# A change to a kernel

A Trainium2 kernel in raw Bass for eight cores. Each change is traced through the code before it is run; then its result is given, and at the end why.

## The inputs

From the reference program:

~~~python
kernel_name = 'mk_recurrent_d1_jaxref_1024_37c899'
~~~

The reference program's inputs, by name, type and shape, before any split over the cores:

~~~text
L0_attn_input_sequence: float32 [8, 2048, 1024]
L0_attn_steps_raw: float32 [256]
L0_attn_G_raw: float32 [256]
L0_attn_A_raw: float32 [256]
L0_attn_B_mat: float32 [256, 1024, 2]
L0_attn_C_mat: float32 [1024, 256, 2]
L0_attn_D_vec: float32 [1024]
L0_ffn_gate_w: float32 [16, 1024]
L0_ffn_gate_bias: float32 [16]
L0_ffn_gate_proj: float32 [16, 1408, 1024]
L0_ffn_up_proj: float32 [16, 1408, 1024]
L0_ffn_down_proj: float32 [16, 1024, 1408]
L0_ffn_shared_gate_w: float32 [2816, 1024]
L0_ffn_shared_up_w: float32 [2816, 1024]
L0_ffn_shared_down_w: float32 [1024, 2816]
~~~

## The kernel

This version passes the check below. Parts that the changes do not touch are left out, as marked.

~~~python
import numpy as np
import ml_dtypes
from contextlib import ExitStack
import concourse.bass as bass
import concourse.mybir as mybir
from concourse.bass_utils import run_bass_kernel_spmd
F32 = mybir.dt.float32
BF16 = mybir.dt.bfloat16
I32 = mybir.dt.int32
AF = mybir.ActivationFunctionType
ALU = mybir.AluOpType
AX = mybir.AxisListType
H = 1024
# ... lines 14 to 21 left out
IC = 11
NO = 18
K = 4
N0 = 8
NR = 47
N1 = N0 + NR
NST = N1 + 8
M0, M1, MT = 2 * N0, 2 * N1, 2 * NST
# ... lines 30 to 37 stand in the diff
FAR = 4000
CF = {}
_o = 0
for _nm, _w in (("ident", 128), ("tril", 128), ("gwT", 128), ("bias", 16),
                ("prm", 6), ("iota", NR), ("iok", 16), ("l16", 256),
# ... lines 43 to 46 left out
SMALL = ("steps", "Sv", "rS", "alpha", "m12", "m21", "m22", "ap2", "det", "beta",
         "rbeta", "n11", "n12", "n21", "n22", "sig2", "s1", "s2", "gr", "ar")
NP = 6
DL = 1
# ... lines 51 to 53 left out
WS = 8
NTI = M1 - M0
SIDE = 4
SIDE2 = 12
def build_nc():
    nc = bass.Bass("TRN2", target_bir_lowering=False)
    x_d = nc.dram_tensor("x", [L, H], F32, kind="ExternalInput")
    out_d = nc.dram_tensor("out", [L, H], F32, kind="ExternalOutput")
    bT_d = nc.dram_tensor("bT", [H, 2 * P], F32, kind="ExternalInput")
# ... lines 63 to 74 stand in the diff
    def sem(name):
        return es.enter_context(nc.semaphore(name))
# ... lines 77 to 79 left out
    def at(name, cols, dt, off):
        return nc.alloc_sbuf_tensor_at(name, [128, cols], dt, offset=off)
# ... lines 82 to 89 left out
        def put(self, name, cols, dt):
            return at(name, cols, dt, self.take(cols * size[dt]))
    R = Region(BASE, TOP)
    wset = R.put("wset", S, BF16)
# ... lines 94 to 96 left out
    xgT = [R.put(f"xgT{i}", 2 * H, BF16) for i in range(2)]
# ... lines 98 to 107 left out
    prm = {nm: R.put("p_" + nm, 2, F32) for nm in SMALL}
    zre = R.put("zre", 4, F32)
    zim = R.put("zim", 4, F32)
    q4 = [R.put(f"q4_{i}", 4, F32) for i in range(4)]
# ... lines 112 to 114 left out
    xl1 = R.put("xl1", 4, F32)
# ... lines 116 to 120 left out
    tril = cf[:, CF["tril"]:CF["tril"] + 128]
    identb = cb[:, 0:128]
    before = cb[:, 128:256]
    onesb = cb[:, 256:384]
    iotab = cb[:, 384:512]
# ... lines 126 to 132 stand in the diff
    K22 = R.put("K22", 256, F32)
    G0 = R.pos
    G = [R.put(f"G{m}", 512, F32) for m in range(4)]
    bu_in = R.put("bu_in", 512, F32)
    xts = R.put("xts", H, BF16)
    s_o = R.put("s_o", H, BF16)
# ... lines 139 to 143 left out
    wcm = at("wcm", 1024, F32, G0 + 8192 + 2048)
# ... lines 145 to 183 left out
    sg = [RF.put(f"sg{i}", H, F32) for i in range(2)]
    ysb = [ysb0] + [at(f"ysb{1 + i}", H, F32, SG0 + 4096 * (i - 1)) for i in range(3)]
# ... lines 186 to 189 left out
    ps_y = [psum(f"ps_y{i}", 512, F32) for i in range(2)]
    ps_t = psum("ps_t", 1024, BF16)
    ps_s = psum("ps_s", 512, F32)
    ps_ln = [[ps_g[0], ps_g[1]], [ps_u[0], ps_u[1]]]
# ... lines 194 to 201 stand in the diff
    s_xt = [sem(f"s_xt{i}") for i in range(4)]
    s_xg = [sem(f"s_xg{i}") for i in range(4)]
# ... lines 204 to 214 left out
    s_pv = sem("s_pv")
    s_pa = sem("s_pa")
# ... lines 217 to 226 left out
    s_score = sem("s_score")
# ... lines 228 to 237 left out
    s_wev = sem("s_wev")
    s_tr = sem("s_tr")
    s_ev = sem("s_ev")
    s_gu = sem("s_gu")
    s_sil = sem("s_sil")
    s_m = sem("s_m")
    s_d = sem("s_d")
    s_yev = sem("s_yev")
# ... lines 246 to 249 left out
    s_recv = sem("s_recv")
    s_x2f = sem("s_x2f")
    s_x2b = sem("s_x2b")
    s_yc = sem("s_yc")
# ... lines 254 to 258 left out
            return None
        return r // 2, 3 * (r % 2) + place
# ... lines 261 to 267 stand in the diff
        return s_ld[b], 16 * NSUB[b] * (min(n, N1) - N0 + 1)
    def x_landed(m):
        routed = [i for i in range(m % 4, m + 1, 4) if M0 <= i < M1]
        if M0 <= m < M1:
# ... lines 272 to 275 left out
    with nc.Block() as block:
        @block.sync
        def _(sync):
# ... lines 279 to 287 left out
            def load_x(m, tt):
                sync.wait_ge(s_xst[tt % 2], 16 * (tt // 2 + 1))
                if m >= 4:
                    sync.wait_ge(s_tr, m - 3)
                sync.dma_start(out=xt[m % 4][:, :],
                               in_=xn_d[tt * 128:(tt + 1) * 128, :]
                               ).then_inc(s_xt[m % 4], 16)
            def store_y(m):
                sync.wait_ge(s_yev, half(m, 1) + 1)
# ... lines 297 to 315 left out
            for m in range(4):
                load_x(m, m)
            for n in range(NST + DL):
# ... lines 319 to 326 stand in the diff
                        out=Dbc[:, :], in_=bass.AP(dvec_d, 0, [[0, 128], [1, H]])
                    ).then_inc(s_dld, 16)
                for t in range(2):
                    if n < N0:
# ... lines 331 to 335 left out
                ci = r // 2
                if r % 2 == 0 and 0 <= ci <= NCH + 1:
                    if 2 <= ci:
                        sync.wait_ge(s_recv, 5 * (ci - 1))
                        sync.dma_start(out=sdr_d[(ci - 2) * 128:(ci - 1) * 128, :],
                                       in_=s_o[:, :]).then_inc(s_sst, 16)
                    if ci < NCH:
# ... lines 343 to 345 left out
                        else:
                            sync.wait_ge(s_G, ci)
# ... lines 348 to 354 left out
                nd = n - DL
# ... lines 356 to 358 left out
                if n == N1:
                    sync.wait_ge(s_sst, 16 * NCH)
                    sync.wait_ge(s_wc, 1)
                    sync.wait_ge(*y_stored(M1 - 1))
# ... lines 363 to 382 left out
            sync.wait_ge(s_out[1], 128)
        @block.gpsimd
# ... lines 385 to 391 stand in the diff
                        in_=w_d[b][j][0:128, :]).then_inc(s_w0[b], 16)
            gpsimd.dma_start(
                out=B_bf.ap().rearrange("p (h c) -> p h c", h=HC),
                in_=bT_d.ap().rearrange("(h p) c -> p h c", p=128)).then_inc(s_bld, 16)
            last_row = gpsimd.to_reg(NO * 128 - 1)
            def gather(m):
                gpsimd.wait_ge(s_tr, m - 3)
                gpsimd.indirect_dma_start(
                    out=xt[m % 4][:, :], out_offset=None, in_=xn_d[:, :],
                    in_offset=bass.IndirectOffsetOnAxis(
                        ap=idx_tok[:, m - M0:m - M0 + 1], axis=0)
                ).then_inc(s_xg[m % 4], 16)
            gpsimd.wait_ge(s_idx, 1)
            gather(M0)
            gather(M0 + 1)
            def load_block(n, b):
# ... lines 408 to 414 stand in the diff
                        gpsimd.dma_start(out=dst, in_=w_d[b][j][17 * 128:, :]
                                         ).then_inc(s_ld[b], 16)
                        continue
                    gpsimd.indirect_dma_start(
                        out=dst, out_offset=None, in_=w_d[b][j][:, :],
                        in_offset=bass.IndirectOffsetOnAxis(
                            ap=ldidx[:, n - N0:n - N0 + 1], axis=0),
                        bounds_check=last_row, oob_is_err=False
                    ).then_inc(s_ld[b], 16)
            for n in range(N0, N1 + 1 + DL):
                if n <= N1:
# ... lines 426 to 431 stand in the diff
                        if m < M1:
                            gather(m)
                    load_block(n, 2)
                if n == WS + 2:
# ... lines 436 to 440 left out
            for m in range(M1 - 4, M1):
                gpsimd.wait_ge(*y_stored(m))
            for t in range(16):
                if t >= 2:
                    gpsimd.wait_ge(s_yc, half(t - 2, 1) + 1)
# ... lines 446 to 452 left out
        def _(tensor):
# ... lines 454 to 464 left out
            for tt in range(NTT):
                tensor.wait_ge(s_xn, tt + 1)
                for rnd in range(2):
                    if tt >= 2:
                        tensor.wait_ge((s_le0, s_le1)[rnd], tt - 1)
                    for q in range(4):
                        c0 = (rnd * 4 + q) * 128
# ... lines 472 to 478 left out
            def turn_x(m):
                tensor.wait_ge(*x_landed(m))
                if m > 0:
                    tensor.wait_ge(s_ev, m)
# ... lines 483 to 485 left out
                t.then_inc(s_tr, 1)
            def gate_up(n, j):
# ... lines 488 to 495 stand in the diff
                    for m, ps in ((0, ps_g), (1, ps_u)):
                        for hc in range(HC):
                            o = CO[c] + (2 * hc + m) * CW[c] + (2 * (j % 2) + q) * 128
                            ins = tensor.matmul(
                                ps[k % 2][:, q * 256:(q + 1) * 256],
                                wset[:, o:o + 128],
# ... lines 502 to 527 stand in the diff
                if k == 0:
                    tensor.wait_ge(s_G, ci + 1)
                    if ci == 0:
                        tensor.wait_ge(s_wev, 2)
                if k == 3:
                    tensor.wait_ge(s_x2b, ci + 1)
                    if ci == 0:
                        tensor.wait_ge(s_cld, 16)
                if ci > 0 or k > 0:
                    tensor.wait_ge(s_recv, 5 * ci + k)
# ... lines 538 to 547 stand in the diff
                    else:
                        c0 = ct * H + (k - 3) * 512
                        t = tensor.matmul(ps_s[:, :], x2b[:, cs],
                                          C_bf[:, c0:c0 + 512],
                                          start=(ct == 0), stop=(ct == 3))
                t.then_inc(s_rec, 1)
            def place(n, i):
                if n < N0 and i < 2:
# ... lines 556 to 582 left out
                elif n in (TS, TS + 1):
                    tensor.wait_ge(s_hot, n - TS + 1)
                    tensor.wait_ge(s_bue, 2 * n + 2)
                    for q in range(32):
                        t = tensor.matmul(
                            ps_s[:, 0:2 * NTI], rowh[:, q * 128:(q + 1) * 128],
# ... lines 589 to 591 left out
                elif n in (WS, WS + 1) and i == 2:
                    tensor.wait_ge(s_wc, 1)
# ... lines 594 to 600 stand in the diff
                    t.then_inc(s_wt, 1)
                elif rec_stage(n, i):
# ... lines 603 to 607 left out
            for n in range(NST + DL):
                if n < NST:
                    gate_up(n, 0)
# ... lines 611 to 622 stand in the diff
                    gate_up(n, 3)
                    place(n, 0)
# ... lines 625 to 627 left out
        @block.scalar
        def _(scalar):
# ... lines 630 to 641 stand in the diff
                    scalar.wait_ge(s_sq, tt - 1)
                scalar.activation(junk[tt % 2][:, :], xs[tt][:, :],
                                  AF.Square, accum_out=ssq[:, tt:tt + 1]
                                  ).then_inc(s_sq, 1)
            def deviation(g):
                scalar.wait_ge(s_var, g + 1)
                scalar.activation(rstd[:, 2 * g:2 * g + 2], ssq[:, 2 * g:2 * g + 2],
                                  AF.Sqrt, bias=eps[:, :]).then_inc(s_sd, 1)
# ... lines 650 to 652 left out
            for tt in range(NTT):
# ... lines 654 to 656 left out
                scalar.activation(xnb[tt % 2][:, :], xs[tt][:, :],
                                  AF.Copy).then_inc(s_xnb, 1)
# ... lines 659 to 662 left out
                scalar.wait_ge(s_lt, 2 * tt + 2)
                if tt >= 2:
# ... lines 665 to 670 stand in the diff
            def silu(n, j):
                k, w = pair(n, j), 512 if j < 5 else 256
                scalar.wait_ge(s_gu, k + 1)
                if k >= 2:
                    scalar.wait_ge(s_m, k - 1)
                scalar.activation(sil[k % 2][:, 0:w], ps_g[k % 2][:, 0:w],
                                  AF.Silu).then_inc(s_sil, 1)
            def out_y(m, h):
# ... lines 679 to 686 stand in the diff
                    scalar.wait_ge(s_bust, 16 * m)
                scalar.activation(bu_sb[:, :], ps_s[:, :], AF.Copy).then_inc(s_bue, 1)
            def out_gate(t):
                scalar.wait_ge(s_yc, half(t, 1) + 1)
                scalar.activation(sg[t % 2][:, :], acc[t % 2][:, :],
                                  AF.Silu).then_inc(s_fs, 1)
            def out_x2(n):
                for i in range(3):
                    st = rec_stage(n, i)
                    if st and st[1] == 2:
                        ci = st[0]
                        scalar.wait_ge(s_x2f, ci + 1)
                        if ci > 0:
                            scalar.wait_ge(s_rec, 5 * ci)
                        scalar.activation(x2b[:, 0:256], G[0][:, 0:256], AF.Copy)
                        scalar.activation(x2b[:, 256:512], G[0][:, 256:512], AF.Copy,
                                          scale=-1.0).then_inc(s_x2b, 1)
            for n in range(NST + DL):
                nd = n - DL
                if n < NST:
                    silu(n, 0)
# ... lines 708 to 717 stand in the diff
                if n < NST:
                    silu(n, 2)
                if nd >= N1:
                    out_gate(2 * (nd - N1) + 1)
                if n < NST:
                    silu(n, 3)
                    if n < N0:
# ... lines 725 to 730 left out
        def _(vector):
            n_dve = 0
            def done(ins):
                nonlocal n_dve
                n_dve += 1
                ins.then_inc(s_dve, 1)
                vector.wait_ge(s_dve, n_dve)
            p_ = {nm: prm[nm][:, :] for nm in SMALL}
            s1, s2 = p_["s1"], p_["s2"]
            vector.memset(eps[:, :], 1e-5)
            vector.memset(S1[0][:, :], 0.0)
            vector.memset(S2[0][:, :], 0.0)
# ... lines 743 to 788 stand in the diff
            def variance(g, t):
                done(t)
                cs = slice(2 * g, 2 * g + 2)
                done(vector.tensor_scalar_mul(mean[:, cs], mean[:, cs], 1.0 / H))
                done(vector.tensor_mul(rstd[:, cs], mean[:, cs], mean[:, cs]))
                vector.wait_ge(s_sq, 2 * g + 2)
                vector.scalar_tensor_tensor(ssq[:, cs], ssq[:, cs], 1.0 / H, rstd[:, cs],
                                            ALU.mult, ALU.subtract).then_inc(s_var, 1)
            def norm(tt):
                if tt % 2 == 0:
                    cs = slice(tt, tt + 2)
# ... lines 800 to 807 left out
            for tt in range(NTT):
# ... lines 809 to 815 left out
                if tt >= 2:
# ... lines 817 to 822 stand in the diff
                return t.ap().rearrange("p (a b) -> p a b", b=n)
            def v1(t):
                return t.ap().rearrange("p (a o) -> p a o", o=1)
            def bc_in(t, cols, n):
                return bass.AP(t, 0, [[cols, 128], [1, cols], [0, n]])
            def bc_c(nm, reps, n):
                return bass.AP(cf, CF[nm], [[NCF, 128], [0, reps], [1, n]])
# ... lines 830 to 843 left out
            def routing():
                vector.wait_ge(s_score, 1)
# ... lines 846 to 890 left out
            def places():
# ... lines 892 to 894 left out
                vector.tensor_copy(slot[:, :], ps_s[:, 0:256]).then_inc(s_prev, 1)
# ... lines 896 to 952 left out
            def take_tokens(g):
                vector.wait_ge(s_tok, g + 1)
                if g == 0:
                    vector.tensor_copy(toks[:, :], ps_s[:, 0:2 * NTI]).then_inc(s_toke, 1)
                    return
                vector.wait_ge(s_toke, 1)
                vector.tensor_add(toks[:, :], toks[:, :],
                                  ps_s[:, 0:2 * NTI]).then_inc(s_toke, 1)
                vector.wait_ge(s_toke, 2)
                vector.scalar_tensor_tensor(
                    idx_tok[:, :], toks[:, NTI:2 * NTI], 128.0, toks[:, 0:NTI],
                    ALU.mult, ALU.add).then_inc(s_idx, 1)
            def loads():
# ... lines 966 to 979 left out
                done(vector.tensor_scalar(row, cnt, 128.0,
                                          cf[:, CF["pcol"]:CF["pcol"] + 1],
                                          ALU.mult, ALU.add))
# ... lines 983 to 990 left out
            def pq(t, row, c0, rows, n):
# ... lines 992 to 997 stand in the diff
                done(vector.memset(pq(Pq, 0, 0, 4, 1), 1.0))
                yield
                done(vector.memset(pq(Qq, 0, 0, 4, 1), 0.0))
                yield
                zr, zi = v1(zre), v1(zim)
                done(vector.tensor_copy(pq(Pq, 0, 1, 4, 1), zr))
                yield
                done(vector.tensor_copy(pq(Qq, 0, 1, 4, 1), zi))
# ... lines 1006 to 1008 left out
                while c < 129:
# ... lines 1010 to 1020 left out
                    d1, d2 = dd(dA, n, 4), dd(dB, n, 4)
# ... lines 1022 to 1036 left out
                d1, d2 = dd(dA, 128, 2), dd(dB, 128, 2)
# ... lines 1038 to 1052 left out
                for mi in range(4):
# ... lines 1054 to 1056 left out
                    done(vector.tensor_tensor(d1, base, c2("n11" if mi < 2 else "n21", 128),
                                              ALU.mult))
                    yield
                    done(vector.tensor_tensor(d2, base, c2("n12" if mi < 2 else "n22", 128),
                                              ALU.mult))
                    yield
                    dm = d1 if mi < 2 else d2
# ... lines 1064 to 1067 left out
                    yield
                    done(vector.tensor_tensor(d1, d1, c2("m21", 128), ALU.mult))
# ... lines 1070 to 1103 stand in the diff
            def r4(t, cols, a, b, c, o=0):
                return bass.AP(t, o, [[cols, 128], [a, 2], [b, 2], [c, 128]])
            def g4(t):
                return r4(t, 512, 256, 128, 1)
            def make_G(ci):
# ... lines 1109 to 1122 stand in the diff
                if k == 5:
                    if ci + 1 < NCH:
                        make_G(ci + 1)
                    return
                a, b = S1[ci % 2], S2[ci % 2]
                an, bn = S1[1 - ci % 2], S2[1 - ci % 2]
# ... lines 1129 to 1143 stand in the diff
                elif k == 2:
                    vector.tensor_tensor(g4(G[1]), r4(Qq, 516, 0, 129, 1),
                                         g4(ps_s), ALU.mult).then_inc(s_recv, 1)
                    done(vector.tensor_tensor(g4(G[2]), r4(K21, 256, 0, 128, 1),
                                              r4(a, 4, 2, 1, 0), ALU.mult))
                    vector.wait_ge(s_recv, 5 * ci + 3)
                    done(vector.tensor_add(G[0][:, :], G[0][:, :], G[1][:, :]))
                    done(vector.tensor_tensor(g4(G[1]), r4(K22, 256, 0, 128, 1),
                                              r4(b, 4, 2, 1, 0), ALU.mult))
                    done(vector.tensor_add(G[0][:, :], G[0][:, :], G[2][:, :]))
                    vector.tensor_add(G[0][:, :], G[0][:, :],
                                      G[1][:, :]).then_inc(s_x2f, 1)
# ... lines 1156 to 1160 left out
                    vector.wait_ge(s_x2f, ci + 1)
                    done(vector.tensor_copy(
                        v1(bn), bass.AP(G[0], 127, [[512, 128], [128, 4], [1, 1]])))
                else:
                    h = k - 3
                    hs = slice(h * 512, (h + 1) * 512)
                    if h == 0:
                        vector.wait_ge(s_xtsld, 16 * (ci + 1))
                        if ci == 0:
                            vector.wait_ge(s_dld, 16)
                        else:
                            vector.wait_ge(s_sst, 16 * ci)
                    else:
                        vector.wait_ge(s_recv, 5 * ci + k)
                    done(vector.tensor_mul(G[3][:, :], xts[:, hs], Dbc[:, hs]))
                    vector.wait_ge(s_rec, 5 * ci + k + 1)
                    vector.tensor_add(s_o[:, hs], G[3][:, :],
                                      ps_s[:, :]).then_inc(s_recv, 1)
# ... lines 1179 to 1186 left out
            def add_shared(t):
                for h in range(2):
                    hs = slice(h * 512, (h + 1) * 512)
                    vector.wait_ge(s_d, half(M1 + t, h) + 1)
                    vector.tensor_add(acc[t % 2][:, hs], acc[t % 2][:, hs],
                                      ps_y[h][:, :]).then_inc(s_yc, 1)
# ... lines 1193 to 1230 left out
            def beside_down(n):
# ... lines 1232 to 1235 left out
                elif n == TS:
                    rest(later)
                    take_tokens(0)
                    some(second, SIDE2)
                elif n == TS + 1:
                    rest(second)
                    take_tokens(1)
                elif n < WS:
                    some(powers, SIDE2)
# ... lines 1245 to 1252 stand in the diff
                elif rec_stage(n, 2):
                    recur(*rec_stage(n, 2))
# ... lines 1255 to 1257 left out
            for n in range(NST + DL):
                e = 2 * (n - DL - N1)
                for j in range(NP):
                    if j == 2:
                        if n > 0:
                            beside_down(n - 1)
# ... lines 1264 to 1276 stand in the diff
                            add_shared(e + 1)
                    if n < NST:
# ... lines 1279 to 1288 left out
def kernel(L0_attn_input_sequence, L0_attn_steps_raw, L0_attn_G_raw,
# ... lines 1290 to 1305 left out
    sd = np.asarray(L0_ffn_shared_down_w, f32).reshape(H, 2, I_E).transpose(1, 0, 2)
    d_all = np.concatenate([sd[0:1], np.asarray(L0_ffn_down_proj, f32),
                            sd[1:2]]).transpose(0, 2, 1)
    ws = {}
    c0 = 0
    for b, w in enumerate(CW + (H,)):
        if b < 3:
            gu = np.stack([g_all[:, :, c0:c0 + w], u_all[:, :, c0:c0 + w]], axis=2)
# ... lines 1314 to 1323 stand in the diff
        cf[:, CF[nm]:CF[nm] + a.shape[-1]] = a
    p = np.arange(128)
    const("ident", np.eye(128))
    const("tril", np.triu(np.ones((128, 128))))
    const("gwT", gate_w.T.reshape(HC, 128, 16).transpose(1, 0, 2).reshape(128, 128))
    const("bias", np.asarray(L0_ffn_gate_bias, f32).reshape(1, 16))
    const("prm", np.concatenate(
        [np.asarray(a, f32).reshape(2, 128).T
# ... lines 1332 to 1339 left out
    cb = np.concatenate([np.eye(128), np.triu(np.ones((128, 128)), 1),
                         np.ones((128, 128)), np.tile(p[None], (128, 1))],
# ... lines 1342 to 1350 left out
~~~

## The check

Each version is built for the chip and then run in the instruction-level simulator with its race detector on. The run must end, and the outputs must be finite and agree with the reference within bounds. A version can fail by a data race, a semaphore race, a deadlock, NaN or inf, wrong values, a read of memory that it has not written, or a refusal by the build. The simulator fills memory that was never written with NaN and refuses most reads of bytes that still belong to an earlier tile.

## Change 1, to the kernel above

~~~diff
--- before.py
+++ after.py
@@ -30,8 +30,8 @@
 CW = (512, 512, 384)
 CIC = (4, 4, 3)
 CO = (0, 8192, 16384)
-WDO = 22528
-BLK = ((0, 8192), (8192, 8192), (16384, 6144), (22528, 11264))
+WDO = (22528, 28160)
+BLK = ((0, 8192), (8192, 8192), (16384, 6144), (22528, 5632), (28160, 5632))
 S = 33792
 SUB = [[(o, min(2048, n - o)) for o in range(0, n, 2048)] for _, n in BLK]
 NSUB = [len(_s) for _s in SUB]
@@ -63,12 +63,13 @@
     cT_d = nc.dram_tensor("cT", [2 * P, H], F32, kind="ExternalInput")
     dvec_d = nc.dram_tensor("dvec", [1, H], F32, kind="ExternalInput")
     w_d = [[nc.dram_tensor(f"w{b}_{j}", [NO * 128, n], F32, kind="ExternalInput")
-            for j, (_, n) in enumerate(SUB[b])] for b in range(4)]
+            for j, (_, n) in enumerate(SUB[b])] for b in range(5)]
     cf_d = nc.dram_tensor("cf", [128, NCF], F32, kind="ExternalInput")
     cb_d = nc.dram_tensor("cb", [128, 512], BF16, kind="ExternalInput")
     xn_d = nc.dram_tensor("xn", [L, H], BF16, kind="Internal")
     bu_d = nc.dram_tensor("bu", [L, 2 * P], F32, kind="Internal")
     sdr_d = nc.dram_tensor("s", [L, H], BF16, kind="Internal")
+    xT_d = nc.dram_tensor("xT", [N0 * 128, 2 * H], BF16, kind="Internal")
     y0_d = nc.dram_tensor("y0", [L, H], F32, kind="Internal")
     ys_d = nc.dram_tensor("ys", [NR * 256, H], F32, kind="Internal")
     es = ExitStack()
@@ -126,7 +127,7 @@
     U0 = R.pos
     C_bf = R.put("C_bf", 4 * H, BF16)
     Dbc = R.put("Dbc", H, F32)
-    W = R.put("W", 4 * 256, F32)
+    W = R.put("W", 3 * 256, F32)
     Pq = R.put("Pq", 4 * 129, F32)
     Qq = R.put("Qq", 4 * 129, F32)
     K21 = R.put("K21", 256, F32)
@@ -194,8 +195,10 @@
     s_cst = sem("s_cst")
     s_x = [sem(f"s_x{i}") for i in range(8)]
     s_xst = [sem(f"s_xst{i}") for i in range(2)]
-    s_w0 = [sem(f"s_w0_{b}") for b in range(4)]
-    s_ld = [sem(f"s_ld{b}") for b in range(4)]
+    s_w0 = [sem(f"s_w0_{b}") for b in range(5)]
+    s_ld = [sem(f"s_ld{b}") for b in range(5)]
+    s_xTst = sem("s_xTst")
+    s_xTld = sem("s_xTld")
     s_bld = sem("s_bld")
     s_cld = sem("s_cld")
     s_dld = sem("s_dld")
@@ -261,7 +264,7 @@
     def pair(n, j):
         return NP * n + j
     def half(m, h):
-        return 2 * m + h
+        return 2 * m + h if m >= M1 else 4 * (m // 2) + 2 * h + m % 2
     def loaded(n, b):
         if n < N0:
             return s_w0[b], 16 * NSUB[b]
@@ -319,8 +322,18 @@
                 for m in (2 * n + 4, 2 * n + 5):
                     if m < M0:
                         load_x(m, m)
-                    if M1 <= m < MT:
-                        load_x(m, m - M1)
+                if n < N0:
+                    sync.wait_ge(s_ev, 2 * n + 2)
+                    sync.dma_start(out=xT_d[n * 128:(n + 1) * 128, :],
+                                   in_=xgT[n % 2][:, :]).then_inc(s_xTst, 16)
+                if N1 <= n + 1 < NST:
+                    i = n + 1 - N1
+                    if i == 0:
+                        sync.wait_ge(s_xTst, 16 * N0)
+                    sync.wait_ge(s_gu, pair(n - 1, NP - 1) + 1)
+                    sync.dma_start(out=xgT[(n + 1) % 2][:, :],
+                                   in_=xT_d[i * 128:(i + 1) * 128, :]
+                                   ).then_inc(s_xTld, 16)
                 if n == WS:
                     sync.wait_ge(s_gate, NTT)
                     sync.dma_start(
@@ -385,7 +398,7 @@
         def _(gpsimd):
             for g in range(8):
                 gpsimd.wait_ge(s_x[g], 32)
-            for b in range(4):
+            for b in range(5):
                 for j, (o, w) in enumerate(SUB[b]):
                     gpsimd.dma_start(
                         out=wset[:, BLK[b][0] + o:BLK[b][0] + o + w],
@@ -408,7 +421,7 @@
                 if b < 3:
                     gpsimd.wait_ge(s_gu, pair(n - 1, 2 * b + 1) + 1)
                 else:
-                    gpsimd.wait_ge(s_d, half(2 * n - 1, 1) + 1)
+                    gpsimd.wait_ge(s_d, half(2 * n - 1, b - 3) + 1)
                 for j, (o, w) in enumerate(SUB[b]):
                     dst = wset[:, BLK[b][0] + o:BLK[b][0] + o + w]
                     if n == N1:
@@ -426,6 +439,7 @@
                     load_block(n, 0)
                 if n - DL >= N0:
                     load_block(n - DL, 3)
+                    load_block(n - DL, 4)
                 if n <= N1:
                     load_block(n, 1)
                     for m in (2 * n + 2, 2 * n + 3):
@@ -488,8 +502,10 @@
                 k, c = pair(n, j), j // 2
                 if j % 2 == 0 and (n == 0 or N0 <= n <= N1):
                     tensor.wait_ge(*loaded(n, c))
-                if j == 0:
+                if j == 0 and n < N1:
                     tensor.wait_ge(s_ev, 2 * n + 2)
+                elif j == 0:
+                    tensor.wait_ge(s_xTld, 16 * (n - N1 + 1))
                 if k >= 2:
                     tensor.wait_ge(s_m, k - 1)
                 for q in range(2 if j < 5 else 1):
@@ -502,26 +518,26 @@
                                 xgT[n % 2][:, hc * 256:(hc + 1) * 256],
                                 start=(hc == 0), stop=(hc == HC - 1))
                 ins.then_inc(s_gu, 1)
-            def down(n, t):
-                m = 2 * n + t
+            def down(n, t, h):
+                u = half(2 * n + t, h)
                 if t == 0:
                     if n == 0 or N0 <= n <= N1:
-                        tensor.wait_ge(*loaded(n, 3))
-                    tensor.wait_ge(s_m, pair(n, NP - 1) + 1)
-                for h in range(2):
-                    if m == 0:
-                        tensor.wait_ge(s_score, 1)
-                    elif m <= M1:
-                        tensor.wait_ge(s_yev, half(m - 1, h) + 1)
-                    else:
-                        tensor.wait_ge(s_yc, half(m - 1 - M1, h) + 1)
-                    for ic in range(IC):
-                        o = WDO + ic * H + h * 512
-                        ins = tensor.matmul(
-                            ps_y[h][:, :],
-                            act[n % 2][:, ic * 256 + t * 128:ic * 256 + (t + 1) * 128],
-                            wset[:, o:o + 512], start=(ic == 0), stop=(ic == IC - 1))
-                    ins.then_inc(s_d, 1)
+                        tensor.wait_ge(*loaded(n, 3 + h))
+                    if h == 0:
+                        tensor.wait_ge(s_m, pair(n, NP - 1) + 1)
+                if u < 2:
+                    tensor.wait_ge(s_score, 1)
+                elif u - 2 < 2 * M1:
+                    tensor.wait_ge(s_yev, u - 1)
+                else:
+                    tensor.wait_ge(s_yc, u - 1 - 2 * M1)
+                for ic in range(IC):
+                    o = WDO[h] + ic * 512
+                    ins = tensor.matmul(
+                        ps_y[u % 2][:, :],
+                        act[n % 2][:, ic * 256 + t * 128:ic * 256 + (t + 1) * 128],
+                        wset[:, o:o + 512], start=(ic == 0), stop=(ic == IC - 1))
+                ins.then_inc(s_d, 1)
             def recur(ci, k):
                 if k > 4:
                     return
@@ -538,10 +554,8 @@
                 for ct in range(4):
                     cs = slice(ct * 128, (ct + 1) * 128)
                     if k == 0:
-                        for m in range(2):
-                            t = tensor.matmul(ps_s[:, m * 4 + ct:m * 4 + ct + 1],
-                                              G[m][:, cs], tril[:, 127:128],
-                                              start=True, stop=True)
+                        t = tensor.matmul(ps_s[:, ct:ct + 1], G[0][:, cs],
+                                          tril[:, 127:128], start=True, stop=True)
                     elif k < 3:
                         t = tensor.matmul(ps_s[:, cs], G[1 + k][:, cs], tril,
                                           start=True, stop=True)
@@ -594,7 +608,7 @@
                     tensor.wait_ge(s_bue, NTT)
                     if n > WS:
                         tensor.wait_ge(s_wev, 1)
-                    for q in range(4):
+                    for q in range(4 if n == WS else 2):
                         c0 = (n - WS) * 512 + q * 128
                         t = tensor.transpose(ps_s[:, q * 128:(q + 1) * 128],
                                              wcm[:, c0:c0 + 128], ident)
@@ -611,12 +625,20 @@
                     gate_up(n, 1)
                 if n >= DL:
                     place(n - 1, 2)
-                    down(n - DL, 0)
-                if n + 1 < NST:
+                    down(n - DL, 0, 0)
+                    if n - DL < N1:
+                        down(n - DL, 1, 0)
+                    else:
+                        down(n - DL, 0, 1)
+                if n + 1 < N1:
                     turn_x(2 * n + 2)
                 if n >= DL:
-                    down(n - DL, 1)
-                if n + 1 < NST:
+                    if n - DL < N1:
+                        down(n - DL, 0, 1)
+                    else:
+                        down(n - DL, 1, 0)
+                    down(n - DL, 1, 1)
+                if n + 1 < N1:
                     turn_x(2 * n + 3)
                 if n < NST:
                     gate_up(n, 2)
@@ -630,12 +652,6 @@
             scalar.wait_ge(s_cst, 32)
             scalar.activation(prm["steps"][:, :], cf[:, CF["prm"]:CF["prm"] + 2],
                               AF.Sigmoid).then_inc(s_pa, 1)
-            scalar.wait_ge(s_pv, 1)
-            scalar.activation(prm["s2"][:, :], prm["s1"][:, :], AF.Tanh,
-                              scale=1.0 / 1.99).then_inc(s_pa, 1)
-            scalar.wait_ge(s_pv, 2)
-            scalar.activation(prm["beta"][:, :], prm["s2"][:, :],
-                              AF.Sqrt).then_inc(s_pa, 1)
             def square(tt):
                 scalar.wait_ge(s_x[tt // 2], 32)
                 if tt >= 2:
@@ -665,6 +681,14 @@
                     scalar.wait_ge(s_gate, tt - 1)
                 scalar.activation(xn_f[tt % 2][:, 512:1024], ps_ln[tt % 2][1][:, :],
                                   AF.Copy).then_inc(s_le1, 1)
+                if tt == 3:
+                    scalar.wait_ge(s_pv, 1)
+                    scalar.activation(prm["s2"][:, :], prm["s1"][:, :], AF.Tanh,
+                                      scale=1.0 / 1.99).then_inc(s_pa, 1)
+                if tt == 9:
+                    scalar.wait_ge(s_pv, 2)
+                    scalar.activation(prm["beta"][:, :], prm["s2"][:, :],
+                                      AF.Sqrt).then_inc(s_pa, 1)
             scalar.wait_ge(s_gate, NTT)
             scalar.activation(score[:, :], ps_y[0][:, 0:256],
                               AF.Sigmoid).then_inc(s_score, 1)
@@ -679,8 +703,9 @@
                 scalar.wait_ge(s_d, half(m, h) + 1)
                 if h == 0 and m >= 4:
                     scalar.wait_ge(*y_stored(m - 4))
-                scalar.activation(ysb[m % 4][:, h * 512:(h + 1) * 512], ps_y[h][:, :],
-                                  AF.Copy).then_inc(s_yev, 1)
+                scalar.activation(ysb[m % 4][:, h * 512:(h + 1) * 512],
+                                  ps_y[half(m, h) % 2][:, :], AF.Copy
+                                  ).then_inc(s_yev, 1)
             def out_bu(m):
                 scalar.wait_ge(s_bu, m + 1)
                 if m >= 1:
@@ -708,10 +733,10 @@
                     silu(n, 1)
                 if 0 <= nd < N1:
                     out_y(2 * nd, 0)
-                    out_y(2 * nd, 1)
+                    out_y(2 * nd + 1, 0)
                 out_x2(n - 1)
                 if 0 <= nd < N1:
-                    out_y(2 * nd + 1, 0)
+                    out_y(2 * nd, 1)
                     out_y(2 * nd + 1, 1)
                 if nd >= N1:
                     out_gate(2 * (nd - N1))
@@ -743,46 +768,94 @@
             vector.wait_ge(s_cst, 32)
             graw = cf[:, CF["prm"] + 2:CF["prm"] + 4]
             araw = cf[:, CF["prm"] + 4:CF["prm"] + 6]
-            done(vector.tensor_scalar_max(p_["gr"], graw, 0.0))
-            done(vector.tensor_scalar_max(p_["ar"], araw, 0.0))
-            vector.wait_ge(s_pa, 1)
-            done(vector.tensor_mul(s1, p_["steps"], p_["gr"]))
-            done(vector.tensor_scalar_add(p_["Sv"], s1, 1.0))
-            done(vector.reciprocal(p_["rS"], p_["Sv"]))
-            done(vector.tensor_mul(s1, p_["steps"], p_["steps"]))
-            done(vector.tensor_mul(s1, s1, p_["ar"]))
-            vector.tensor_mul(s1, s1, p_["rS"]).then_inc(s_pv, 1)
-            vector.wait_ge(s_pa, 2)
-            done(vector.tensor_scalar_mul(p_["alpha"], s2, 1.99))
-            done(vector.reciprocal(s1, p_["steps"]))
-            done(vector.tensor_mul(s2, p_["alpha"], s1))
-            done(vector.tensor_scalar_mul(p_["m12"], s2, -1.0))
-            done(vector.tensor_mul(p_["m21"], p_["steps"], p_["rS"]))
-            done(vector.tensor_scalar(p_["m22"], p_["alpha"], -1.0, 1.0,
-                                      ALU.mult, ALU.add))
-            done(vector.tensor_add(s1, p_["rS"], p_["m22"]))
-            done(vector.tensor_scalar_mul(p_["ap2"], s1, 0.5))
-            done(vector.tensor_mul(s1, p_["rS"], p_["m22"]))
-            done(vector.tensor_mul(s2, p_["m12"], p_["m21"]))
-            done(vector.tensor_sub(p_["det"], s1, s2))
-            done(vector.tensor_mul(s1, p_["ap2"], p_["ap2"]))
-            done(vector.tensor_sub(s2, p_["det"], s1))
-            vector.tensor_scalar_max(s2, s2, 1e-20).then_inc(s_pv, 1)
-            vector.wait_ge(s_pa, 3)
-            done(vector.reciprocal(p_["rbeta"], p_["beta"]))
-            done(vector.tensor_sub(s1, p_["rS"], p_["ap2"]))
-            done(vector.tensor_mul(p_["n11"], s1, p_["rbeta"]))
-            done(vector.tensor_mul(p_["n12"], p_["m12"], p_["rbeta"]))
-            done(vector.tensor_mul(p_["n21"], p_["m21"], p_["rbeta"]))
-            done(vector.tensor_sub(s1, p_["m22"], p_["ap2"]))
-            done(vector.tensor_mul(p_["n22"], s1, p_["rbeta"]))
-            done(vector.tensor_mul(p_["sig2"], p_["steps"], p_["m21"]))
-            done(vector.reciprocal(s1, p_["det"]))
-            done(vector.tensor_copy(zre[:, 0:2], p_["ap2"]))
-            done(vector.tensor_copy(zim[:, 0:2], p_["beta"]))
-            done(vector.tensor_mul(zre[:, 2:4], p_["ap2"], s1))
-            done(vector.tensor_mul(s2, p_["beta"], s1))
-            done(vector.tensor_scalar_mul(zim[:, 2:4], s2, -1.0))
+            def steps_of(part):
+                if part == 0:
+                    done(vector.tensor_scalar_max(p_["gr"], graw, 0.0))
+                    yield
+                    done(vector.tensor_scalar_max(p_["ar"], araw, 0.0))
+                    yield
+                    vector.wait_ge(s_pa, 1)
+                    done(vector.tensor_mul(s1, p_["steps"], p_["gr"]))
+                    yield
+                    done(vector.tensor_scalar_add(p_["Sv"], s1, 1.0))
+                    yield
+                    done(vector.reciprocal(p_["rS"], p_["Sv"]))
+                    yield
+                    done(vector.tensor_mul(s1, p_["steps"], p_["steps"]))
+                    yield
+                    done(vector.tensor_mul(s1, s1, p_["ar"]))
+                    yield
+                    vector.tensor_mul(s1, s1, p_["rS"]).then_inc(s_pv, 1)
+                    yield
+                if part == 1:
+                    vector.wait_ge(s_pa, 2)
+                    done(vector.tensor_scalar_mul(p_["alpha"], s2, 1.99))
+                    yield
+                    done(vector.reciprocal(s1, p_["steps"]))
+                    yield
+                    done(vector.tensor_mul(s2, p_["alpha"], s1))
+                    yield
+                    done(vector.tensor_scalar_mul(p_["m12"], s2, -1.0))
+                    yield
+                    done(vector.tensor_mul(p_["m21"], p_["steps"], p_["rS"]))
+                    yield
+                    done(vector.tensor_scalar(p_["m22"], p_["alpha"], -1.0, 1.0,
+                                              ALU.mult, ALU.add))
+                    yield
+                    done(vector.tensor_add(s1, p_["rS"], p_["m22"]))
+                    yield
+                    done(vector.tensor_scalar_mul(p_["ap2"], s1, 0.5))
+                    yield
+                    done(vector.tensor_mul(s1, p_["rS"], p_["m22"]))
+                    yield
+                    done(vector.tensor_mul(s2, p_["m12"], p_["m21"]))
+                    yield
+                    done(vector.tensor_sub(p_["det"], s1, s2))
+                    yield
+                    done(vector.tensor_mul(s1, p_["ap2"], p_["ap2"]))
+                    yield
+                    done(vector.tensor_sub(s2, p_["det"], s1))
+                    yield
+                    vector.tensor_scalar_max(s2, s2, 1e-20).then_inc(s_pv, 1)
+                    yield
+                if part == 2:
+                    vector.wait_ge(s_pa, 3)
+                    done(vector.reciprocal(p_["rbeta"], p_["beta"]))
+                    yield
+                    done(vector.tensor_sub(s1, p_["rS"], p_["ap2"]))
+                    yield
+                    done(vector.tensor_mul(p_["n11"], s1, p_["rbeta"]))
+                    yield
+                    done(vector.tensor_mul(p_["n12"], p_["m12"], p_["rbeta"]))
+                    yield
+                    done(vector.tensor_mul(p_["n21"], p_["m21"], p_["rbeta"]))
+                    yield
+                    done(vector.tensor_sub(s1, p_["m22"], p_["ap2"]))
+                    yield
+                    done(vector.tensor_mul(p_["n22"], s1, p_["rbeta"]))
+                    yield
+                    done(vector.tensor_mul(p_["sig2"], p_["steps"], p_["m21"]))
+                    yield
+                    done(vector.reciprocal(s1, p_["det"]))
+                    yield
+                    done(vector.tensor_copy(zre[:, 0:2], p_["ap2"]))
+                    yield
+                    done(vector.tensor_copy(zim[:, 0:2], p_["beta"]))
+                    yield
+                    done(vector.tensor_mul(zre[:, 2:4], p_["ap2"], s1))
+                    yield
+                    done(vector.tensor_mul(s2, p_["beta"], s1))
+                    yield
+                    done(vector.tensor_scalar_mul(zim[:, 2:4], s2, -1.0))
+                    yield
+            def some(gen, n):
+                for _ in range(n):
+                    if next(gen, 0) == 0:
+                        return
+            def rest(gen):
+                for _ in gen:
+                    pass
+            prm_0, prm_1, prm_2 = steps_of(0), steps_of(1), steps_of(2)
             def add_up(tt):
                 vector.wait_ge(s_x[tt // 2], 32)
                 return vector.reduce_sum(mean[:, tt:tt + 1], xs[tt][:, :], axis=AX.X)
@@ -817,6 +890,12 @@
                     vector.wait_ge(s_gate, tt - 1)
                 vector.tensor_copy(xn_f[tt % 2][:, 0:512],
                                    ps_ln[tt % 2][0][:, :]).then_inc(s_le0, 1)
+                if tt in (0, 1):
+                    some(prm_0, 4)
+                elif 5 <= tt < 9:
+                    some(prm_1, 4)
+                elif 11 <= tt < 14:
+                    some(prm_2, 5)
                 if tt % 2 == 1 and tt + 1 < NTT:
                     norm(tt + 1)
             def v3(t, n):
@@ -992,6 +1071,10 @@
                 return bass.AP(t, row * 129 + c0, [[516, 128], [129, rows], [1, n]])
             def dd(t, n, rows):
                 return bass.AP(t, 0, [[516, 128], [n, rows], [1, n]])
+            def w_cols(i):
+                return wcm[:, i * 256:(i + 1) * 256].rearrange("p (a b) -> p a b", b=128)
+            def end_c(t):
+                return bass.AP(t, 127, [[516, 128], [129, 2], [0, 128]])
             def c2(nm, n):
                 return bass.AP(prm[nm], 0, [[2, 128], [1, 2], [0, n]])
             def tables():
@@ -1070,34 +1153,34 @@
                     yield
                     done(vector.tensor_tensor(d2, d2, c2("sig2", 128), ALU.mult))
                     yield
-                    t = vector.tensor_add(
-                        wcm[:, mi * 256:(mi + 1) * 256].rearrange(
-                            "p (a b) -> p a b", b=128), d1, d2)
+                    t = vector.tensor_add(w_cols(mi if mi < 2 else mi - 1), d1, d2)
                     if mi < 3:
                         done(t)
                     yield
+                    if mi == 1:
+                        done(vector.tensor_tensor(d1, w_cols(0), end_c(Pq), ALU.mult))
+                        yield
+                        done(vector.tensor_tensor(d2, w_cols(1), end_c(Qq), ALU.mult))
+                        yield
+                        done(vector.tensor_add(w_cols(0), d1, d2))
+                        yield
                 t.then_inc(s_wc, 1)
             def places_first():
                 yield from places()
                 yield from loads()
                 yield from tokens(0)
-            def some(gen, n):
-                for _ in range(n):
-                    if next(gen, 0) == 0:
-                        return
-            def rest(gen):
-                for _ in gen:
-                    pass
             def times_up(n, j):
                 k, w = pair(n, j), 512 if j < 5 else 256
                 vector.wait_ge(s_sil, k + 1)
-                if n >= 2 and j == 0:
+                if j == 0 and n >= 2:
                     vector.wait_ge(s_d, half(2 * n - 3, 1) + 1)
                 vector.tensor_mul(act[n % 2][:, j * 512:j * 512 + w],
                                   sil[k % 2][:, 0:w], ps_u[k % 2][:, 0:w]
                                   ).then_inc(s_m, 1)
             def out_x(m):
                 vector.wait_ge(s_tr, m + 1)
+                if 4 <= m < M0 + 4 and m % 2 == 0:
+                    vector.wait_ge(s_xTst, 16 * (m // 2 - 1))
                 vector.tensor_copy(
                     bass.AP(xgT[m // 2 % 2], (m % 2) * 128, [[2 * H, 128], [256, HC], [1, 128]]),
                     ps_t.ap().rearrange("p (h c) -> p h c", h=HC)).then_inc(s_ev, 1)
@@ -1109,14 +1192,12 @@
                 vector.wait_ge(s_buld, 16 * (ci + 1))
                 if ci > 0:
                     vector.wait_ge(s_recv, 5 * ci)
-                for m in range(4):
+                for i, m in enumerate((0, 2, 3)):
                     t = vector.tensor_tensor(
                         G[m].ap().rearrange("p (a b) -> p a b", a=2),
-                        bass.AP(W, m * 256, [[1024, 128], [0, 2], [1, 256]]),
+                        bass.AP(W, i * 256, [[768, 128], [0, 2], [1, 256]]),
                         bu_in.ap().rearrange("p (a b) -> p a b", a=2), ALU.mult)
                 t.then_inc(s_G, 1)
-            def col4(t, o):
-                return bass.AP(t, o, [[516, 128], [0, 2], [129, 2]])
             def two(t):
                 return bass.AP(t, 0, [[2, 128], [0, 2], [1, 2]])
             def recur(ci, k):
@@ -1129,15 +1210,7 @@
                 if k < 3:
                     vector.wait_ge(s_rec, 5 * ci + k + 1)
                 if k == 0:
-                    done(vector.tensor_tensor(
-                        v3(xl1, 2), col4(Pq, 127),
-                        ps_s[:, 0:4].rearrange("p (a b) -> p a b", b=2), ALU.mult))
-                    t = vector.tensor_tensor(
-                        v3(q4[0], 2), col4(Qq, 127),
-                        ps_s[:, 4:8].rearrange("p (a b) -> p a b", b=2), ALU.mult)
-                    t.then_inc(s_recv, 1)
-                    vector.wait_ge(s_recv, 5 * ci + 1)
-                    done(vector.tensor_add(xl1[:, :], xl1[:, :], q4[0][:, :]))
+                    vector.tensor_copy(xl1[:, :], ps_s[:, 0:4]).then_inc(s_recv, 1)
                 elif k == 1:
                     vector.tensor_tensor(g4(G[0]), r4(Pq, 516, 0, 129, 1),
                                          g4(ps_s), ALU.mult).then_inc(s_recv, 1)
@@ -1245,8 +1318,9 @@
                 elif n in (WS, WS + 1):
                     vector.wait_ge(s_wt, n - WS + 1)
                     c0 = (n - WS) * 512
-                    vector.tensor_copy(W[:, c0:c0 + 512],
-                                       ps_s[:, :]).then_inc(s_wev, 1)
+                    w = min(512, 768 - c0)
+                    vector.tensor_copy(W[:, c0:c0 + w],
+                                       ps_s[:, 0:w]).then_inc(s_wev, 1)
                 elif n == CH0 - 1:
                     vector.wait_ge(s_wev, 2)
                     make_G(0)
@@ -1264,13 +1338,13 @@
                         if e >= 0:
                             add_pair(e, 3)
                             add_shared(e)
-                        if n + 1 < NST:
+                        if n + 1 < N1:
                             out_x(2 * n + 2)
                         if e >= 0:
                             add_pair(e + 1, 0)
                             add_pair(e + 1, 1)
                             add_pair(e + 1, 2)
-                        if n + 1 < NST:
+                        if n + 1 < N1:
                             out_x(2 * n + 3)
                         if e >= 0:
                             add_pair(e + 1, 3)
@@ -1314,10 +1388,12 @@
             blk = gu.reshape(NO, HC, 128, 2, w).transpose(0, 2, 1, 3, 4)
             c0 += w
         else:
-            blk = d_all.reshape(NO, IC, 128, H).transpose(0, 2, 1, 3)
-        blk = blk.reshape(NO * 128, BLK[b][1])
-        for j, (off, n) in enumerate(SUB[b]):
-            ws[f"w{b}_{j}"] = np.ascontiguousarray(blk[:, off:off + n])
+            blk = d_all.reshape(NO, IC, 128, 2, 512).transpose(0, 2, 3, 1, 4)
+        blk = blk.reshape(NO * 128, -1)
+        for i in ((b,) if b < 3 else (3, 4)):
+            for j, (off, n) in enumerate(SUB[i]):
+                off += (i - b) * BLK[3][1]
+                ws[f"w{i}_{j}"] = np.ascontiguousarray(blk[:, off:off + n])
     cf = np.zeros((128, NCF), f32)
     def const(nm, a):
         a = np.asarray(a, f32)
~~~

### Trace

1. Hunks in order.
   - `BLK` splits the down block into 3 and 4 (5632 columns each); `w_d`, `s_w0` and `s_ld` grow to five.
   - `xT_d`, `s_xTst`, `s_xTld` are new. `W` shrinks to 768 columns.
   - `half` is reordered for m < M1 = 110.
   - Sync stores `xgT` for n < 8 and reloads it for tiles 55 to 62.
   - `load_block` handles b = 4. `gate_up` waits on `s_xTld` from N1.
   - `down(n, t, h)` picks its bank by `u % 2`.
   - `recur` k == 0 drops the G[1] matmul. WS+1 does two transposes.
   - The tensor, scalar and vector orders change. Parameter work becomes generators. `out_x` waits on `s_xTst`. `tables` folds two weight sets. The host splits the down weights.

2. Does the `half` order match its users? For tile n < 55, u = 4n + 2h + t. Tensor issues (0,0), (1,0), (0,1), (1,1), which is 4n to 4n+3; scalar runs `out_y` in that order. For n ≥ 55, u = 4n + 2t + h, and tensor switches to (0,0), (0,1), (1,0), (1,1). `add_shared` reads `ps_y[h]`, and u % 2 = h there. Bank reuse: u = 5 waits `s_yev` ≥ 4, so unit 3 is out; u = 220 waits 219, covering unit 218; u = 222 waits `s_yc` ≥ 1, covering unit 220. Banks are protected.

3. `half(t, 1) + 1` is also used against `s_yc` with t in 0..15, which now takes the new branch. t = 0 gives 3 rather than 2; t = 1 gives 4; t = 14 gives 31 of 32. Even t over-waits for the first half of `add_shared(t + 1)`. Is that a cycle? Scalar stops in `out_gate(0)` after `silu(n,1)`. Tensor reaches `down(55,1,0)` on `s_yc` ≥ 1, and vector reaches `add_shared(1)` in its j == 2 block; no printed line there needs `s_fs`. Gpsimd at t = 2 waits 3, needing only earlier gathers. It is late but not stuck in the printed lines; the finishing code is left out.

4. Down weights: `load_block(n, 3 + h)` waits `half(2n-1, h) + 1`, that is 4(n-1) + 2h + 2, so both row halves of that column half are finished. `down` waits `loaded(n, 3 + h)` at t == 0 for each h, before t = 1 in both orders. The host transpose (0,2,3,1,4) puts h outside ic, matching `WDO[h] + ic * 512`. The `act` guard `half(2n-3, 1)` is 4n-5, still the last unit of tile n-2. These agree.

5. Recurrence. The old xl1 was Pend·ΣW0·bu + Qend·ΣW1·bu, and both ends are per-column constants, so folding them into `w_cols(0)` is equal. `end_c` starts at 127 with step 129 over rows 0 and 1, as `col4` did. `w_cols(1)` is overwritten by mi = 2 only after the fold, each step through `done`. `wcm` fills 768 columns; four then two transposes supply them, and W copies 512 then 256. `make_G` uses stride 768 and i = 0, 1, 2 for G[0], G[2], G[3], as k = 1, 2 read. The xl1 copy signals `s_recv`, and k == 2 waits 5ci + 3 later. `tables` gains three yields; whether its driver has slack depends on lines left out.

6. Parameters: prm_0 has 8 yields, taken 4 + 4 at tt = 0, 1; prm_1 has 14 within 16; prm_2 has 14 within 15. Scalar waits `s_pv` 1 at tt = 3 and 2 at tt = 9; vector needs `s_pa` 2 at tt = 5 and 3 at tt = 11. Each producer precedes, and no cycle appears.

7. The store to `xT_d`. Sync at n = 0 waits `s_ev` ≥ 2 and stores xgT[0], adding 16 to `s_xTst`; at n = 1 it waits `s_ev` ≥ 4 and stores xgT[1], adding to the same semaphore. Vector's `out_x(4)`, overwriting xgT[0], waits `s_xTst` ≥ 16·(4//2 − 1) = 16. Can store 1 be in flight then? `out_x(3)` brings `s_ev` to 4 and precedes `out_x(4)` on vector, so store 1 may be issued before that wait. Does anything make store 0 land first? The printed sync lines between are `load_x` (waiting `s_xst`, `s_tr`) and the `s_ev` wait; none concerns `s_xTst`. The Trainium skill's DMA page says completion is not FIFO per issuing engine, and that two in-flight DMAs on one semaphore can let the first threshold pass early through the second's partial increments. So, as far as the printed lines show, 16 can be a mixture of stores 0 and 1. A middle trip, m = 10, waits 64, with store 4 possibly counting as far as the printed lines show. At m = 18 the wait of 128 is the total of all eight, and is sound.

8. The reload has the same shape. Sync at n = 54 issues load 0 into xgT[1] after tile 53's gates; at n = 55, load 1 into xgT[0] after tile 54's. Tensor for tile 55 waits `s_xTld` ≥ 16, a wait that follows tile 54's gates in its own order, so load 1 can already be counting. Nothing printed requires load 0 to have landed before load 1 is issued. One threshold can be met by two DMAs. The last, 16·8, is sound.

9. Buffer freedom otherwise: load i waits for tile n-1's last `s_gu`, the last reader of that parity. The DRAM reads follow `s_xTst` ≥ 128, all eight stores. The tokens match, since tiles 55 to 62 repeat rows 0 to 1023. Only the shared counters look weak.

10. Weighing: steps 2 to 6 leave arithmetic and progress intact as far as printed. Steps 7 and 8 leave thresholds of 16·k on single semaphores, with two DMAs outstanding as far as printed; elsewhere the x loads are spread over four `s_xt` and two `s_xst`. The first met is `out_x(4)`. The forecast is a semaphore race, with a pass left only if the detector takes same-queue completions as ordered.

Verdict before the run: it fails with a semaphore race (chance of passing: 36 in 100).

### Result

The version failed with a semaphore race.

~~~text
SemaphoreRace: SP (I-641) increments semaphore 122:s_xTld from 16 to 32 and is not ordered after PE (I-17350)'s wait for it >= 16, which can be met by SP (I-635) (incremented it to 16) and also by this update: on hardware the wait may pass after either.
~~~

## Trying a fix

Step 8 of the trace found this fault. I-635 and I-641 on SP are the loads counted to 16 and 32 on `s_xTld`, for tiles 55 and 56; I-17350 is PE's wait before tile 55. Each parity needs its own counter. Step 7's counter, `s_xTst`, is split likewise.

~~~diff
--- before.py
+++ after.py
@@ -198,6 +198,6 @@
     s_w0 = [sem(f"s_w0_{b}") for b in range(5)]
     s_ld = [sem(f"s_ld{b}") for b in range(5)]
-    s_xTst = sem("s_xTst")
-    s_xTld = sem("s_xTld")
+    s_xTst = [sem(f"s_xTst{i}") for i in range(2)]
+    s_xTld = [sem(f"s_xTld{i}") for i in range(2)]
     s_bld = sem("s_bld")
     s_cld = sem("s_cld")
@@ -326,13 +326,14 @@
                     sync.wait_ge(s_ev, 2 * n + 2)
                     sync.dma_start(out=xT_d[n * 128:(n + 1) * 128, :],
-                                   in_=xgT[n % 2][:, :]).then_inc(s_xTst, 16)
+                                   in_=xgT[n % 2][:, :]).then_inc(s_xTst[n % 2], 16)
                 if N1 <= n + 1 < NST:
                     i = n + 1 - N1
                     if i == 0:
-                        sync.wait_ge(s_xTst, 16 * N0)
+                        sync.wait_ge(s_xTst[0], 16 * (N0 // 2))
+                        sync.wait_ge(s_xTst[1], 16 * (N0 // 2))
                     sync.wait_ge(s_gu, pair(n - 1, NP - 1) + 1)
                     sync.dma_start(out=xgT[(n + 1) % 2][:, :],
                                    in_=xT_d[i * 128:(i + 1) * 128, :]
-                                   ).then_inc(s_xTld, 16)
+                                   ).then_inc(s_xTld[i % 2], 16)
                 if n == WS:
                     sync.wait_ge(s_gate, NTT)
@@ -506,5 +507,5 @@
                     tensor.wait_ge(s_ev, 2 * n + 2)
                 elif j == 0:
-                    tensor.wait_ge(s_xTld, 16 * (n - N1 + 1))
+                    tensor.wait_ge(s_xTld[(n - N1) % 2], 16 * ((n - N1) // 2 + 1))
                 if k >= 2:
                     tensor.wait_ge(s_m, k - 1)
@@ -1181,5 +1182,5 @@
                 vector.wait_ge(s_tr, m + 1)
                 if 4 <= m < M0 + 4 and m % 2 == 0:
-                    vector.wait_ge(s_xTst, 16 * (m // 2 - 1))
+                    vector.wait_ge(s_xTst[m // 2 % 2], 16 * (m // 4))
                 vector.tensor_copy(
                     bass.AP(xgT[m // 2 % 2], (m % 2) * 128, [[2 * H, 128], [256, HC], [1, 128]]),
~~~

Load i + 2 follows the `s_gu` count of tile 55 + i, whose gates follow the wait for load i. Store n + 2 follows `out_x(2 * n + 5)`, behind the wait for store n. So every later increment on one counter is ordered after the earlier wait. Each counter ends at 64, and the final store waits ask for exactly that. Two more semaphores should fit. A fault hidden in the left-out finishing code is the main remaining risk. Chance of passing: 87 in 100.

The patched version passed the check.

The run confirms that one counter per parity, on loads and stores, passes; it was not run on a chip. The two halves were not tested apart, so the store half is not proven needed. The patch cures the fault and gives up no overlap, at the price of two semaphores. Still to tidy: `out_gate` waits `s_yc` at `half(t, 1) + 1`, one count more than its tile needs when t is even.

## Why change 1 failed

The deciding rule, from the message and the Trainium skill's DMA page: a threshold is sound if no increment beyond those it means to count can reach the semaphore before the wait passes. An extra increment is also safe when it is ordered after the increments that the wait counts. Load 1's increment is ordered after neither the wait nor load 0's completion. The original had no such loads: it filled `xgT` through `turn_x` and `out_x`, gated by `s_ev`. On a chip tile 55's gates could read an incomplete `xgT[1]`; not run on a chip.

The trace in hindsight. The forecast was right, and step 8 decided it.

Step 10's "The first met is `out_x(4)`" is right about program order, but the message reports a later wait. Step 10 is false in counting `s_xst` among the semaphores of the x loads: `load_x` waits on `s_xst` and increments `s_xt`. Step 9's "rows 0 to 1023" holds for rows of `xT_d`: at 256 tokens a tile, tiles 55 to 62 repeat 2048 rows of `xn_d`.

The message does not name step 7's store pair, and that step's "printed sync lines between" skips left-out sync lines. The patched version removes the pattern: store 2, on `s_xTst[0]`, waits `s_ev` ≥ 6, after `out_x(4)`'s wait.

Steps 3 and 5 rested partly on left-out lines, for the finishing code and the slack for the added yields; the patched version leaves both unchanged and passes.

To carry over. When a change adds double-buffered DMAs that count on one semaphore, check whether the next DMA is issued only after the wait for the previous one has passed, or only after the previous one's full count has arrived. If neither holds, and the wait does not ask for the total of all that are in flight, either give each in-flight slot its own semaphore or add one of these orders.
